# A change to a kernel

A Trainium2 kernel in raw Bass. Each change is traced through the code before it is run; then its result is given, and at the end why.

## The inputs

From the reference program:

~~~python
kernel_name = 'mk_cond_seq_d1_seqx_r4_b30a02'
~~~

The reference program's inputs, by name, type and shape:

~~~text
x: float32 [2, 1024, 256]
cond_1024: float32 [2, 256]
L0_cond_norm1_w: float32 [256]
L0_cond_film1_w: float32 [256, 512]
L0_cond_film1_b: float32 [512]
L0_cond_q_w: float32 [256, 256]
L0_cond_q_b: float32 [256]
L0_cond_k_w: float32 [256, 256]
L0_cond_k_b: float32 [256]
L0_cond_v_w: float32 [256, 256]
L0_cond_v_b: float32 [256]
L0_cond_proj_w: float32 [256, 256]
L0_cond_proj_b: float32 [256]
L0_cond_norm2_w: float32 [256]
L0_cond_film2_w: float32 [256, 512]
L0_cond_film2_b: float32 [512]
L0_cond_mlp_w1: float32 [256, 1024]
L0_cond_mlp_b1: float32 [1024]
L0_cond_mlp_w2: float32 [1024, 256]
L0_cond_mlp_b2: float32 [256]
~~~

## The kernel

This version passes the check below.

~~~python
from contextlib import ExitStack
import concourse.bass as bass
from concourse import mybir
F32 = mybir.dt.float32
F32R = mybir.dt.float32r
ALU = mybir.AluOpType
ACT = mybir.ActivationFunctionType
AX_X = mybir.AxisListType.X
ds = bass.ds
P = 128
HI, LO = 0, 1
PASSES = [(LO, HI), (HI, LO), (HI, HI)]
EPS = 1e-6
NORM, FB, QB, KB, VB, B1, CND = (0, 12), (2, 14), 6, 8, 10, 18, 26
NVEC = 30
def film_block_kernel(nc, x, vectors, rows, qk_weights, vp_weights, k_w, film1_wT, film2_wT, out_bias,
                      mlp_w1, mlp_w2, out):
    B, N, D = x.shape
    H = mlp_w1.shape[2]
    DT = D // P
    HT = H // P
    KT = N // P
    TILES = B * KT
    GT = 4
    GW = GT * P
    GROUPS = TILES // GT
    SCALE = float(D) ** -0.5
    EARLY = GT // 2 + 2
    VW = D + 2
    assert (B, D, GROUPS, TILES % 2, GW) == (2, 256, 4, 0, 512)
    KW = D + 1
    ctx = ExitStack()
    with ctx:
        def sb(name, shape, dt=F32):
            return ctx.enter_context(nc.sbuf_tensor(name, shape, dt))
        def sem(name):
            return ctx.enter_context(nc.semaphore(name))
        psum = ctx.enter_context(nc.psum_tensor("psum", [P, 8, 512], F32))
        x_rows = sb("x_rows", [P, TILES, D])
        hT = sb("hT", [P, 2, DT, B * N], F32R)
        G_all = sb("G_all", [P, TILES, 2, DT, P], F32R)
        V_all = sb("V_all", [P, TILES, 2, D], F32R)
        w1 = sb("w1", [P, 2, DT, H], F32R)
        w2 = sb("w2", [P, 2, HT, D], F32R)
        raw = sb("raw", [P, DT * (3 * D + KW + 4 * D)])
        probs = sb("probs", [P, 2, N])
        probsT = sb("probsT", [P, 2, 2, KT, P], F32R)
        g_tile = sb("g_tile", [P, 2, 2, DT, P], F32R)
        xn = sb("xn", [P, GT, D])
        h_full = sb("h_full", [P, DT, GW])
        ident = sb("ident", [P, P])
        vcol = sb("vcol", [P, NVEC])
        add_row = sb("add_row", [P, 2, D])
        coef = sb("coef", [P, 2, 2 * DT, B])
        film_sum = sb("film_sum", [P, 2, 2 * DT, B])
        coef_tmp = sb("coef_tmp", [P, 2, DT, B])
        small = sb("small", [P, 8])
        sumsq = sb("sumsq", [P, 2 * TILES])
        meansq = sb("meansq", [P, 2 * TILES])
        rstd = sb("rstd", [P, 2 * TILES])
        power = sb("power", [P, GT])
        key_term = sb("key_term", [P, TILES])
        row_max = sb("row_max", [P, TILES])
        true_max = sb("true_max", [P, TILES])
        exp_bias = sb("exp_bias", [P, TILES])
        row_sum = sb("row_sum", [P, TILES])
        row_inv = sb("row_inv", [P, TILES])
        at = [0]
        def weight(width):
            part = raw[:, at[0]:at[0] + DT * width]
            at[0] += DT * width
            return part.rearrange("p (t n) -> p t n", t=DT)
        wqT, wkT, wvT, wp = weight(D), weight(KW), weight(D), weight(D)
        QK_END, VP_END = DT * (D + KW), at[0]
        film_wT = [weight(2 * D).rearrange("p t n -> p (t n)").rearrange("p (k d) -> p k d", d=D) for _ in range(2)]
        w1_raw, w2_raw = raw[:, 0:DT * H], raw[:, VP_END:VP_END + HT * D]
        flat_probs = probs[:, :, :].rearrange("p a n -> p (a n)")
        bv_wide = flat_probs[:, 0:DT * P].rearrange("p (t n) -> p t n", t=DT)
        wk = flat_probs[:, 256:256 + DT * D].rearrange("p (t n) -> p t n", t=DT)
        wide_rows = flat_probs[:, 768:768 + (B + 2) * D].rearrange("p (r n) -> p r n", n=D)
        gelu_full = flat_probs[:, 0:1024].rearrange("p (a n) -> p a n", a=2)
        gelu = G_all[:, :, :, :, :].rearrange("p t a d n -> p (t a d n)").rearrange(
            "p (m a n) -> p m a n", m=HT, a=2)
        flat_probsT = probsT[:, :, :, :, :].rearrange("p a s k n -> p (a s k n)")
        qk_w = flat_probsT[:, 0:2 * DT * D].rearrange("p (a t n) -> p a t n", a=2, t=DT)
        vp_w = flat_probsT[:, 2 * DT * D:2 * DT * (D + VW)].rearrange(
            "p (a t n) -> p a t n", a=2, t=DT)
        w1_flat = w1[:, :, :, :].rearrange("p a t n -> p a (t n)")
        w2_flat = w2[:, :, :, :].rearrange("p a t n -> p a (t n)")
        def bank(i, w=512):
            return psum[:, i, 0:w]
        vec_in, wqk_in, wvp_in, rows_in, mlp_in = map(sem, ("vec_in", "wqk_in", "wvp_in", "rows_in", "mlp_in"))
        film_in = [sem("film1_in"), sem("film2_in")]
        x_in = [sem(f"x_in{g}") for g in range(GROUPS)]
        g_in = [sem("g_in_even"), sem("g_in_odd")]
        stored = sem("stored")
        zeroed, ident_ready, ones_ready = sem("zeroed"), sem("ident_ready"), sem("ones_ready")
        k_in, wide_in, film_sums = sem("k_in"), sem("wide_in"), sem("film_sums")
        coef_tmp_ready, coef_ready = sem("coef_tmp_ready"), sem("coef_ready")
        qk_done, qk_hi, qk_ready = sem("qk_done"), sem("qk_hi"), sem("qk_ready")
        vp_done, vp_hi, vp_ready = sem("vp_done"), sem("vp_hi"), sem("vp_ready")
        bias_ready = sem("bias_ready")
        wide_ready, addrow_done, addrow_ready = sem("wide_ready"), sem("addrow_done"), sem("addrow_ready")
        mlp_hi, mlp_ready = sem("mlp_hi"), sem("mlp_ready")
        sq_done, mean_done, rstd_done, xn_done = map(sem, ("sq_done", "mean_done", "rstd_done", "xn_done"))
        xT_done, h_hi, h_ready = sem("xT_done"), sem("h_hi"), sem("h_ready")
        G_done, G_hi, G_ready = sem("G_done"), sem("G_hi"), sem("G_ready")
        V_done, V_hi, V_ready = sem("V_done"), sem("V_hi"), sem("V_ready")
        scores_done, max_done, true_max_done, exp_bias_ready = map(
            sem, ("scores_done", "max_done", "true_max_done", "exp_bias_ready"))
        exp_done, probs_turned, probsT_hi, probsT_ready = map(
            sem, ("exp_done", "probs_turned", "probsT_hi", "probsT_ready"))
        inv_done, attn_done, residual_ready, rows_done = map(
            sem, ("inv_done", "attn_done", "residual_ready", "rows_done"))
        hidden_done, gelu_done, gelu_ready, mlp_done = map(
            sem, ("hidden_done", "gelu_done", "gelu_ready", "mlp_done"))
        x_v = x.rearrange("b (p t) n -> p b t n", t=KT)
        out_v = out.rearrange("b (p t) n -> b t p n", t=KT)
        block = ctx.enter_context(nc.Block())
        @block.sync
        def _(sp):
            def load(dst, src, done):
                sp.dma_start(dst, src).then_inc(done, 16)
            def load_x(g):
                b, t = divmod(g * GT, KT)
                load(x_rows[:, g * GT:(g + 1) * GT, :], x_v[:, b, t:t + GT, :], x_in[g])
            load_x(0)
            load(vcol[:, :], vectors, vec_in)
            load(wide_rows, rows.partition_broadcast(P), wide_in)
            load(film_wT[0], film1_wT, film_in[0])
            load(raw[:, 0:QK_END], qk_weights, wqk_in)
            load(wk, k_w, k_in)
            load_x(1)
            load(raw[:, QK_END:VP_END], vp_weights, wvp_in)
            load_x(2)
            load(film_wT[1], film2_wT, film_in[1])
            load(add_row[:, :, :], out_bias.partition_broadcast(P), rows_in)
            load_x(3)
            sp.wait_ge(addrow_done, 1)
            load(w1_raw.rearrange("p (t n) -> p t n", t=DT), mlp_w1, mlp_in)
            sp.wait_ge(coef_ready, 2)
            load(w2_raw.rearrange("p (t n) -> p t n", t=HT), mlp_w2, mlp_in)
            def load_g(t, parity):
                sp.dma_start(g_tile[:, parity, :, :, :].bitcast(F32), G_all[:, ds(t, 1), :, :, :].bitcast(F32)
                             ).then_inc(g_in[parity], 16)
            sp.wait_ge(G_ready, DT)
            load_g(0, 0)
            load_g(1, 1)
            sp.wait_ge(G_ready, DT * GROUPS)
            with sp.Fori(0, TILES // 2 - 1) as i:
                for parity in range(2):
                    sp.wait_ge(scores_done, i * 2 + (parity + 1))
                    load_g(i * 2 + (2 + parity), parity)
            with sp.Fori(0, B) as b:
                for t in range(KT):
                    sp.wait_ge(rows_done, b * KT + (TILES + t + 1))
                    sp.dma_start(out_v[ds(b, 1), t, :, :].rearrange("b p n -> (b p) n"),
                                 x_rows[:, ds(b * KT + t, 1), :].rearrange("p t n -> p (t n)")
                                 ).then_inc(stored, 16)
            sp.wait_ge(stored, 16 * TILES)
        @block.gpsimd
        def _(pool):
            pool.memset(ident[:, :], 0.0).then_inc(zeroed, 1)
            pool.memset(power[:, :], -0.5).then_inc(ones_ready, 1)
            pool.wait_ge(zeroed, 1)
            pool.affine_select(out=ident[:, :], in_=ident[:, :], compare_op=ALU.not_equal, fill=1.0,
                               base=0, pattern=[[-1, P]], channel_multiplier=1).then_inc(ident_ready, 1)
            pool.wait_ge(ones_ready, 1)
            def inverse_rms(n):
                cols = ds(n * GT, GT)
                pool.wait_ge(sq_done, n + 1)
                pool.tensor_scalar(meansq[:, cols], sumsq[:, cols], 1.0 / D, EPS, ALU.mult, ALU.add
                                   ).then_inc(mean_done, 1)
                pool.wait_ge(mean_done, n + 1)
                pool.tensor_tensor(rstd[:, cols], meansq[:, cols], power[:, :], ALU.pow).then_inc(rstd_done, 1)
            for g in range(GROUPS):
                inverse_rms(g)
            pool.wait_ge(addrow_ready, 1)
            pool.wait_ge(xn_done, GROUPS)
            with pool.Fori(0, TILES) as t:
                row = x_rows[:, ds(t, 1), :].rearrange("p t n -> p (t n)")
                pool.tensor_tensor(row, row, add_row[:, 0, :], ALU.add).then_inc(residual_ready, 1)
            pool.wait_ge(mlp_in, 32)
            for src, dst in ((w1_raw, w1_flat), (w2_raw, w2_flat)):
                for c in range(0, 2048, 512):
                    s = slice(c, c + 512)
                    pool.tensor_scalar(dst[:, HI, s], src[:, s], 1.0, 0.0, ALU.mult, ALU.add).then_inc(mlp_hi, 1)
            for n, (src, dst) in enumerate(((w1_raw, w1_flat), (w2_raw, w2_flat))):
                pool.wait_ge(mlp_hi, 4 * (n + 1))
                for c in range(0, 2048, 512):
                    s = slice(c, c + 512)
                    pool.tensor_tensor(dst[:, LO, s], src[:, s], dst[:, HI, s].bitcast(F32), ALU.subtract
                                       ).then_inc(mlp_ready, 1)
            for g in range(GROUPS):
                inverse_rms(g + GROUPS)
                pool.wait_ge(xn_done, g + (GROUPS + 1))
                for j in range(GT):
                    row = x_rows[:, ds(g * GT + j, 1), :].rearrange("p t n -> p (t n)")
                    pool.tensor_tensor(row, row, add_row[:, 1, :], ALU.add).then_inc(residual_ready, 1)
        @block.scalar
        def _(act):
            def squares(g):
                act.wait_ge(x_in[g], 16)
                for j in range(GT):
                    t = g * GT + j
                    last = act.activation(V_all[:, t, 0, :], x_rows[:, t, :], ACT.Square,
                                          accum_out=sumsq[:, t:t + 1])
                last.then_inc(sq_done, 1)
            def columns(n, which, b, tokens):
                act.wait_ge(xT_done, n + 1)
                for d in range(DT):
                    for dst in (h_full[:, d, :], hT[:, HI, d, tokens]):
                        act.activation(dst, bank(d), ACT.Identity, bias=coef[:, which, DT + d, b],
                                       scale=coef[:, which, d, b]).then_inc(h_hi, 1)
            squares(0)
            for i in range(DT):
                act.wait_ge(qk_done, i + 1)
                act.copy(qk_w[:, HI, i, :], bank(4 + i, D)).then_inc(qk_hi, 1)
                for k in range(2):
                    act.copy(vp_w[:, HI, i, D + k:D + k + 1], bank(4 + i)[:, D:D + 1]).then_inc(qk_hi, 1)
            squares(1)
            def group_parts(g):
                for d in range(DT):
                    act.wait_ge(G_done, DT * g + d + 1)
                    act.activation(G_all[:, g * GT:(g + 1) * GT, HI, d, :],
                                   bank(2 + d).rearrange("p (t n) -> p t n", t=GT), ACT.Identity,
                                   bias=small[:, d:d + 1]).then_inc(G_hi, 1)
                for j in range(GT):
                    act.wait_ge(V_done, GT * g + j + 1)
                    act.copy(V_all[:, g * GT + j, HI, :], bank(4 + j, D)).then_inc(V_hi, 1)
            act.wait_ge(coef_ready, 1)
            columns(0, 0, slice(0, 1), slice(0, GW))
            act.wait_ge(vp_done, 1)
            act.copy(vp_w[:, HI, :, 0:D], bank(6).rearrange("p (t n) -> p t n", t=DT)).then_inc(vp_hi, 1)
            squares(2)
            for g in range(1, GROUPS):
                act.wait_ge(h_ready, DT * g)
                columns(g, 0, slice(g // 2, g // 2 + 1), slice(g * GW, (g + 1) * GW))
                if g == 1:
                    act.wait_ge(bias_ready, DT + 1)
                    squares(3)
                group_parts(g - 1)
            group_parts(GROUPS - 1)
            def exp(t, parity):
                act.wait_ge(exp_bias_ready, t + 1)
                act.activation(probs[:, parity, :], psum[:, 2 * parity:2 * parity + 2, :].rearrange("p a n -> p (a n)"),
                               ACT.Exp, bias=exp_bias[:, ds(t, 1)], scale=SCALE,
                               accum_out=row_sum[:, ds(t, 1)]).then_inc(exp_done, 1)
            def turned_hi(t, parity):
                for half in range(2):
                    act.wait_ge(probs_turned, t * 2 + (half + 1))
                    act.copy(probsT[:, parity, HI, 4 * half:4 * half + 4, :].rearrange("p k n -> p (k n)"),
                             bank(4 + half)).then_inc(probsT_hi, 1)
            def tile_pair(i):
                for k in (1, 2):
                    turned_hi(i * 2 + (k - 1), (k - 1) % 2)
                    exp(i * 2 + (k + 1), (k + 1) % 2)
            def squares_after(g):
                act.wait_ge(rows_done, g * GT + GT)
                act.wait_ge(xT_done, g + GROUPS)
                for j in range(GT):
                    last = act.activation(xn[:, j, :], x_rows[:, ds(g * GT + j, 1), :].rearrange("p t n -> p (t n)"),
                                          ACT.Square, accum_out=sumsq[:, ds(g * GT + (TILES + j), 1)])
                last.then_inc(sq_done, 1)
            def columns_after(g):
                act.wait_ge(h_ready, g * DT + DT * GROUPS)
                columns(g + GROUPS, 1, ds(g // 2, 1), ds(g * GW, GW))
            exp(0, 0)
            exp(1, 1)
            with act.Fori(0, EARLY) as i:
                tile_pair(i)
            squares_after(0)
            with act.Fori(EARLY, TILES // 2 - 1) as i:
                tile_pair(i)
            turned_hi(TILES - 2, 0)
            columns_after(0)
            turned_hi(TILES - 1, 1)
            def gelu_tile(g, m):
                n = g * HT + m
                act.wait_ge(hidden_done, n + 1)
                if m >= 2:
                    act.wait_ge(gelu_ready, n - 1)
                for dst in (gelu_full[:, m % 2, :], gelu[:, m, HI, :]):
                    act.activation(dst, bank(2 + m % 2), ACT.Gelu, bias=vcol[:, B1 + m:B1 + m + 1]
                                   ).then_inc(gelu_done, 1)
            def mlp(g, more):
                for m in range(HT):
                    gelu_tile(g, m)
                    if more and m == 1:
                        squares_after(g + 1)
                    if more and m == 5:
                        columns_after(g + 1)
            with act.Fori(0, GROUPS - 1) as g:
                mlp(g, True)
            mlp(GROUPS - 1, False)
        @block.vector
        def _(dve):
            dve.wait_ge(vec_in, 16)
            dve.wait_ge(ident_ready, 1)
            for d in range(DT):
                dve.tensor_scalar(bv_wide[:, d, :], ident[:, :], 0.0, vcol[:, VB + d:VB + d + 1], ALU.mult, ALU.add
                                  ).then_inc(wide_ready, 1)
            def film_products(f, kinds, place):
                for k in kinds:
                    for b in range(B):
                        dve.tensor_tensor_reduce(place(k * B + b), film_wT[f][:, k, :], wide_rows[:, b, :], 1.0, 0.0,
                                                 ALU.mult, ALU.add, film_sum[:, f, k, b:b + 1]).then_inc(film_sums, 1)
            def coefficients(f):
                dve.wait_ge(film_sums, 2 * DT * B * (f + 1))
                for d in range(DT):
                    dve.tensor_scalar(coef_tmp[:, f, d, :], film_sum[:, f, d, :],
                                      vcol[:, FB[f] + d:FB[f] + d + 1], 1.0, ALU.add, ALU.add
                                      ).then_inc(coef_tmp_ready, 1)
                    k = DT + d
                    dve.tensor_scalar(coef[:, f, k, :], film_sum[:, f, k, :],
                                      vcol[:, FB[f] + k:FB[f] + k + 1], None, ALU.add)
                dve.wait_ge(coef_tmp_ready, DT * (f + 1))
                for d in range(DT):
                    last = dve.tensor_scalar(coef[:, f, d, :], coef_tmp[:, f, d, :],
                                             vcol[:, NORM[f] + d:NORM[f] + d + 1], None, ALU.mult)
                last.then_inc(coef_ready, 1)
            def normed_rows(n, t):
                dve.wait_ge(rstd_done, n + 1)
                for j in range(GT):
                    last = dve.tensor_scalar(xn[:, j, :], x_rows[:, ds(t + j, 1), :].rearrange("p t n -> p (t n)"),
                                             rstd[:, ds(n * GT + j, 1)], None, ALU.mult)
                last.then_inc(xn_done, 1)
            def low_columns(n, tokens):
                for d in range(DT):
                    dve.wait_ge(h_hi, n * (2 * DT) + (2 * d + 2))
                    dve.tensor_tensor(hT[:, LO, d, tokens], h_full[:, d, :], hT[:, HI, d, tokens].bitcast(F32),
                                      ALU.subtract).then_inc(h_ready, 1)
            dve.wait_ge(wide_in, 16)
            dve.wait_ge(film_in[0], 16)
            film_products(0, range(2 * DT), lambda n: G_all[:, n, LO, :, :].rearrange("p t n -> p (t n)"))
            coefficients(0)
            normed_rows(0, 0)
            for i in range(DT):
                dve.wait_ge(qk_hi, 3 * i + 3)
                dve.tensor_tensor(qk_w[:, LO, i, :], bank(4 + i, D), qk_w[:, HI, i, :].bitcast(F32), ALU.subtract
                                  ).then_inc(qk_ready, 1)
                for k in range(2):
                    dve.tensor_tensor(vp_w[:, LO, i, D + k:D + k + 1], bank(4 + i)[:, D:D + 1],
                                      vp_w[:, HI, i, D + k:D + k + 1].bitcast(F32), ALU.subtract
                                      ).then_inc(qk_ready, 1)
            dve.wait_ge(k_in, 16)
            bq, bk = wide_rows[:, B, :], wide_rows[:, B + 1, :]
            for n, (a, b) in enumerate([(wk[:, j, :], bq) for j in range(DT)] + [(bk, bq)]):
                dve.tensor_tensor_reduce(G_all[:, n, HI, :, :].rearrange("p t n -> p (t n)"), a, b, 1.0, 0.0,
                                         ALU.mult, ALU.add, small[:, n:n + 1]).then_inc(bias_ready, 1)
            dve.wait_ge(xT_done, 1)
            normed_rows(1, GT)
            low_columns(0, slice(0, GW))
            dve.wait_ge(vp_hi, 1)
            dve.tensor_tensor(vp_w[:, LO, :, 0:D], bank(6).rearrange("p (t n) -> p t n", t=DT),
                              vp_w[:, HI, :, 0:D].bitcast(F32), ALU.subtract).then_inc(vp_ready, 1)
            dve.wait_ge(addrow_done, 1)
            dve.wait_ge(rows_in, 16)
            dve.tensor_tensor(add_row[:, 0, :], bank(7, D), add_row[:, 0, :], ALU.add).then_inc(addrow_ready, 1)
            dve.wait_ge(film_in[1], 16)
            film_products(1, range(DT), lambda n: V_all[:, TILES // 2 + n, LO, :])
            dve.wait_ge(bias_ready, DT + 1)
            def group_parts(g):
                for d in range(DT):
                    dve.wait_ge(G_hi, DT * g + d + 1)
                    dve.scalar_tensor_tensor(out=G_all[:, g * GT:(g + 1) * GT, LO, d, :],
                                             in0=bank(2 + d).rearrange("p (t n) -> p t n", t=GT),
                                             scalar=small[:, d:d + 1],
                                             in1=G_all[:, g * GT:(g + 1) * GT, HI, d, :].bitcast(F32),
                                             op0=ALU.add, op1=ALU.subtract).then_inc(G_ready, 1)
                for j in range(GT):
                    t = g * GT + j
                    dve.wait_ge(V_hi, t + 1)
                    dve.tensor_scalar(key_term[:, t:t + 1], bank(4 + j)[:, D:D + 1], small[:, 2:3], None, ALU.add)
                    dve.tensor_tensor(V_all[:, t, LO, :], bank(4 + j, D), V_all[:, t, HI, :].bitcast(F32),
                                      ALU.subtract).then_inc(V_ready, 1)
            for g in range(1, GROUPS):
                low_columns(g, slice(g * GW, (g + 1) * GW))
                if g + 1 < GROUPS:
                    dve.wait_ge(xT_done, g + 1)
                    normed_rows(g + 1, (g + 1) * GT)
                if g == 1:
                    film_products(1, range(DT, 2 * DT), lambda n: V_all[:, TILES // 2 + n, LO, :])
                    coefficients(1)
                group_parts(g - 1)
            group_parts(GROUPS - 1)
            def row_maximum(t, parity):
                col = ds(t, 1)
                dve.wait_ge(scores_done, t + 1)
                dve.reduce_max(row_max[:, col], psum[:, 2 * parity:2 * parity + 2, :].rearrange("p a n -> p (a n)"),
                               AX_X).then_inc(max_done, 1)
                dve.wait_ge(max_done, t + 1)
                dve.tensor_tensor(true_max[:, col], row_max[:, col], key_term[:, col], ALU.add
                                  ).then_inc(true_max_done, 1)
                dve.wait_ge(true_max_done, t + 1)
                dve.tensor_scalar(exp_bias[:, col], true_max[:, col], key_term[:, col], -SCALE,
                                  ALU.subtract, ALU.mult).then_inc(exp_bias_ready, 1)
            def turned_lo(t, parity):
                for half in range(2):
                    dve.wait_ge(probsT_hi, t * 2 + (half + 1))
                    k = slice(4 * half, 4 * half + 4)
                    dve.tensor_tensor(probsT[:, parity, LO, k, :].rearrange("p k n -> p (k n)"), bank(4 + half),
                                      probsT[:, parity, HI, k, :].rearrange("p k n -> p (k n)").bitcast(F32),
                                      ALU.subtract).then_inc(probsT_ready, 1)
            def add_attention(t, parity):
                col = ds(t, 1)
                dve.wait_ge(attn_done, t + 1)
                dve.reciprocal(row_inv[:, col], row_sum[:, col]).then_inc(inv_done, 1)
                dve.wait_ge(inv_done, t + 1)
                dve.wait_ge(residual_ready, t + 1)
                row = x_rows[:, col, :].rearrange("p t n -> p (t n)")
                dve.scalar_tensor_tensor(out=row, in0=bank(6 + parity, D), scalar=row_inv[:, col], in1=row,
                                         op0=ALU.mult, op1=ALU.add).then_inc(rows_done, 1)
            def tile_pair(i):
                for k in (1, 2):
                    turned_lo(i * 2 + (k - 1), (k - 1) % 2)
                    row_maximum(i * 2 + (k + 1), (k + 1) % 2)
                    add_attention(i * 2 + (k - 1), (k - 1) % 2)
            row_maximum(0, 0)
            row_maximum(1, 1)
            with dve.Fori(0, EARLY + 1) as i:
                tile_pair(i)
            normed_rows(GROUPS, 0)
            with dve.Fori(EARLY + 1, TILES // 2 - 1) as i:
                tile_pair(i)
            turned_lo(TILES - 2, 0)
            add_attention(TILES - 2, 0)
            low_columns(GROUPS, slice(0, GW))
            turned_lo(TILES - 1, 1)
            add_attention(TILES - 1, 1)
            def gelu_low(g, m):
                n = g * HT + m
                dve.wait_ge(gelu_done, n * 2 + 2)
                dve.tensor_tensor(gelu[:, m, LO, :], gelu_full[:, m % 2, :], gelu[:, m, HI, :].bitcast(F32),
                                  ALU.subtract).then_inc(gelu_ready, 1)
            def mlp(g, more):
                for m in range(HT):
                    gelu_low(g, m)
                    if more and m == 2:
                        normed_rows(g + (GROUPS + 1), g * GT + GT)
                    if more and m == 6:
                        low_columns(g + (GROUPS + 1), ds(g * GW + GW, GW))
                for j in range(GT):
                    dve.wait_ge(mlp_done, g * GT + (j + 1))
                    dve.wait_ge(residual_ready, g * GT + (TILES + j + 1))
                    row = x_rows[:, ds(g * GT + j, 1), :].rearrange("p t n -> p (t n)")
                    dve.tensor_tensor(row, bank(4 + j, D), row, ALU.add).then_inc(rows_done, 1)
            with dve.Fori(0, GROUPS - 1) as g:
                mlp(g, True)
            mlp(GROUPS - 1, False)
        @block.tensor
        def _(pe):
            def transpose_rows(n):
                pe.wait_ge(xn_done, n + 1)
                for d in range(DT):
                    for j in range(GT):
                        last = pe.transpose(bank(d)[:, j * P:(j + 1) * P], xn[:, j, d * P:(d + 1) * P], ident[:, :])
                last.then_inc(xT_done, 1)
            def split_matmul(dst, stationary, moving, tiles):
                n = len(tiles) * len(PASSES)
                for a, b in PASSES:
                    for k in tiles:
                        n -= 1
                        last = pe.matmul(dst, stationary(a, k), moving(b, k),
                                         start=(n == len(tiles) * len(PASSES) - 1), stop=(n == 0))
                return last
            def project_g(g):
                pe.wait_ge(h_ready, DT * (g + 1))
                if g > 0:
                    pe.wait_ge(G_ready, DT * g)
                s = slice(g * GW, (g + 1) * GW)
                for j in range(DT):
                    split_matmul(bank(2 + j), lambda a, k: qk_w[:, a, k, j * P:(j + 1) * P],
                                 lambda b, k: hT[:, b, k, s], range(DT)).then_inc(G_done, 1)
            def project_v(g):
                for j in range(GT):
                    if g > 0:
                        pe.wait_ge(V_ready, GT * (g - 1) + j + 1)
                    t = g * GT + j
                    split_matmul(bank(4 + j, VW), lambda a, k: hT[:, a, k, t * P:(t + 1) * P],
                                 lambda b, k: vp_w[:, b, k, :], range(DT)).then_inc(V_done, 1)
            pe.wait_ge(wqk_in, 16)
            for i in range(DT):
                for e in range(DT):
                    last = pe.matmul(bank(4 + i, KW), wqT[:, e, i * P:(i + 1) * P], wkT[:, e, :],
                                     start=(e == 0), stop=(e == DT - 1))
                last.then_inc(qk_done, 1)
            pe.wait_ge(ident_ready, 1)
            transpose_rows(0)
            pe.wait_ge(wvp_in, 16)
            for i in range(DT):
                for e in range(DT):
                    last = pe.matmul(bank(6)[:, i * D:(i + 1) * D], wvT[:, e, i * P:(i + 1) * P], wp[:, e, :],
                                     start=(e == 0), stop=(e == DT - 1))
            last.then_inc(vp_done, 1)
            pe.wait_ge(wide_ready, DT)
            for e in range(DT):
                last = pe.matmul(bank(7, D), bv_wide[:, e, :], wp[:, e, :], start=(e == 0), stop=(e == DT - 1))
            last.then_inc(addrow_done, 1)
            for g in range(GROUPS):
                if g + 1 < GROUPS:
                    pe.wait_ge(h_hi, 2 * DT * (g + 1))
                    transpose_rows(g + 1)
                if g == 0:
                    pe.wait_ge(qk_ready, 3 * DT)
                project_g(g)
                if g == 0:
                    pe.wait_ge(vp_ready, 1)
                    pe.wait_ge(addrow_ready, 1)
                project_v(g)
            def scores(t, parity, b):
                for half in range(2):
                    last = split_matmul(bank(2 * parity + half), lambda a, k: g_tile[:, parity, a, k, :],
                                        lambda s, k: hT[:, s, k, ds(b * N + half * 512, 512)], range(DT))
                last.then_inc(scores_done, 1)
            def transpose_probs(t, parity):
                pe.wait_ge(exp_done, t + 1)
                for half in range(2):
                    for j in range(4):
                        k = 4 * half + j
                        last = pe.transpose(bank(4 + half)[:, j * P:(j + 1) * P], probs[:, parity, k * P:(k + 1) * P],
                                            ident[:, :])
                    last.then_inc(probs_turned, 1)
            def attention(t, parity, b):
                n = 0
                for half in range(2):
                    pe.wait_ge(probsT_ready, t * 2 + (half + 1))
                    for k in range(4 * half, 4 * half + 4):
                        for a, s in PASSES:
                            last = pe.matmul(bank(6 + parity, D), probsT[:, parity, a, k, :],
                                             V_all[:, ds(b * KT + k, 1), s, :].rearrange("p t n -> p (t n)"),
                                             start=(n == 0), stop=(n == KT * len(PASSES) - 1))
                            n += 1
                last.then_inc(attn_done, 1)
            pe.wait_ge(G_ready, DT * GROUPS)
            pe.wait_ge(g_in[0], 16)
            scores(0, 0, 0)
            pe.wait_ge(g_in[1], 16)
            scores(1, 1, 0)
            pe.wait_ge(V_ready, TILES)
            transpose_probs(0, 0)
            with pe.Fori(0, TILES // 2 - 1) as i:
                for k in (1, 2):
                    nxt, now = (k + 1) % 2, k % 2
                    pe.wait_ge(g_in[nxt], (i * 2 + (k + 1)) // 2 * 16 + 16)
                    scores(None, nxt, (i * 2 + (k + 1)) // KT)
                    attention(i * 2 + (k - 1), nxt, (i * 2 + (k - 1)) // KT)
                    transpose_probs(i * 2 + k, now)
            def hidden(g, m):
                n = g * HT + m
                if m >= 2:
                    pe.wait_ge(gelu_done, n * 2 - 2)
                split_matmul(bank(2 + m % 2), lambda a, k: w1[:, a, k, m * P:(m + 1) * P],
                             lambda b, k: hT[:, b, k, ds(g * GW, GW)], range(DT)).then_inc(hidden_done, 1)
            def project_hidden(g, m):
                pe.wait_ge(gelu_ready, g * HT + (m + 1))
                for j in range(GT):
                    for n, (a, b) in enumerate(PASSES):
                        last = pe.matmul(bank(4 + j, D), gelu[:, m, a, j * P:(j + 1) * P], w2[:, b, m, :],
                                         start=(m == 0 and n == 0), stop=(m == HT - 1 and n == len(PASSES) - 1))
                    if m == HT - 1:
                        last.then_inc(mlp_done, 1)
            def mlp(g, more, started=0):
                pe.wait_ge(h_ready, g * DT + DT * (GROUPS + 1))
                for m in range(HT):
                    if m >= started:
                        hidden(g, m)
                    if more and m == 4:
                        transpose_rows(g + (GROUPS + 1))
                    if m == 2:
                        pe.wait_ge(rows_done, g * GT + TILES)
                    if m >= 2:
                        project_hidden(g, m - 2)
                project_hidden(g, HT - 2)
                project_hidden(g, HT - 1)
            transpose_rows(GROUPS)
            attention(TILES - 2, 0, 1)
            transpose_probs(TILES - 1, 1)
            pe.wait_ge(mlp_ready, 8)
            pe.wait_ge(h_ready, DT * (GROUPS + 1))
            hidden(0, 0)
            hidden(0, 1)
            attention(TILES - 1, 1, 1)
            mlp(0, True, started=2)
            with pe.Fori(1, GROUPS - 1) as g:
                mlp(g, True)
            mlp(GROUPS - 1, False)
def laid_out(x, cond_1024, **w):
    import numpy as np
    w = {k.removeprefix("L0_cond_"): np.asarray(v) for k, v in w.items()}
    def by_partition(a):
        return np.ascontiguousarray(a.reshape(-1, P, a.shape[1]).transpose(1, 0, 2))
    def side_by_side(*arrays):
        return np.ascontiguousarray(np.concatenate([by_partition(a).reshape(P, -1) for a in arrays], axis=1))
    wk_bk = np.concatenate([w["k_w"].T, w["k_b"].reshape(-1, 1)], axis=1)
    vectors = [w[n] for n in ("norm1_w", "film1_b", "q_b", "k_b", "v_b", "norm2_w", "film2_b", "mlp_b1")]
    vectors = np.concatenate([v.reshape(-1, P) for v in (*vectors, np.asarray(cond_1024))], axis=0)
    return {
        "x": np.ascontiguousarray(x),
        "vectors": np.ascontiguousarray(vectors.T),
        "rows": np.concatenate([np.asarray(cond_1024), w["q_b"][None], w["k_b"][None]], axis=0),
        "qk_weights": side_by_side(w["q_w"].T, wk_bk),
        "vp_weights": side_by_side(w["v_w"].T, w["proj_w"]),
        "k_w": by_partition(w["k_w"]),
        "film1_wT": by_partition(w["film1_w"].T),
        "film2_wT": by_partition(w["film2_w"].T),
        "out_bias": np.stack([w["proj_b"], w["mlp_b2"]]),
        "mlp_w1": by_partition(w["mlp_w1"]),
        "mlp_w2": by_partition(w["mlp_w2"]),
    }
def kernel(**inputs):
    import concourse.bacc as _bacc
    from concourse import mybir as _mybir
    from concourse.bass_utils import run_bass_kernel_spmd as _run
    nc = _bacc.Bacc("TRN2", target_bir_lowering=False, num_devices=1)
    arrays, args = {}, []
    for name, a in laid_out(**inputs).items():
        arrays[f"in_{name}_dram"] = a
        args.append(nc.dram_tensor(f"in_{name}_dram", a.shape, _mybir.dt.from_np(a.dtype), kind="ExternalInput").ap())
    shape = arrays["in_x_dram"].shape
    args.append(nc.dram_tensor("out_0_dram", shape, _mybir.dt.float32, kind="ExternalOutput").ap())
    film_block_kernel(nc, *args)
    r = _run(nc, [arrays], core_ids=[0])
    return r.results[0]["out_0_dram"]
~~~

## The check

Each version is built for the chip and then run in the instruction-level simulator with its race detector on. The run must end, and the outputs must be finite and agree with the reference within bounds. A version can fail by a data race, a semaphore race, a deadlock, NaN or inf, wrong values, a read of memory that it has not written, or a refusal by the build. The simulator fills memory that was never written with NaN and refuses most reads of bytes that still belong to an earlier tile.

## Change 1, to the kernel above

~~~diff
--- before.py
+++ after.py
@@ -51,9 +51,8 @@
         ident = sb("ident", [P, P])
         vcol = sb("vcol", [P, NVEC])
         add_row = sb("add_row", [P, 2, D])
-        coef = sb("coef", [P, 2, 2 * DT, B])
-        film_sum = sb("film_sum", [P, 2, 2 * DT, B])
-        coef_tmp = sb("coef_tmp", [P, 2, DT, B])
+        coef = sb("coef", [P, 2, B, 2 * DT])
+        film_sum = sb("film_sum", [P, 2, B, 2 * DT])
         small = sb("small", [P, 8])
         sumsq = sb("sumsq", [P, 2 * TILES])
         meansq = sb("meansq", [P, 2 * TILES])
@@ -96,7 +95,7 @@
         stored = sem("stored")
         zeroed, ident_ready, ones_ready = sem("zeroed"), sem("ident_ready"), sem("ones_ready")
         k_in, wide_in, film_sums = sem("k_in"), sem("wide_in"), sem("film_sums")
-        coef_tmp_ready, coef_ready = sem("coef_tmp_ready"), sem("coef_ready")
+        shift_ready, coef_ready = sem("shift_ready"), sem("coef_ready")
         qk_done, qk_hi, qk_ready = sem("qk_done"), sem("qk_hi"), sem("qk_ready")
         vp_done, vp_hi, vp_ready = sem("vp_done"), sem("vp_hi"), sem("vp_ready")
         bias_ready = sem("bias_ready")
@@ -126,11 +125,12 @@
                 load(x_rows[:, g * GT:(g + 1) * GT, :], x_v[:, b, t:t + GT, :], x_in[g])
             load_x(0)
             load(vcol[:, :], vectors, vec_in)
-            load(wide_rows, rows.partition_broadcast(P), wide_in)
+            load(wide_rows[:, 0:B, :], rows[0:B, :].partition_broadcast(P), wide_in)
             load(film_wT[0], film1_wT, film_in[0])
             load(raw[:, 0:QK_END], qk_weights, wqk_in)
+            load_x(1)
             load(wk, k_w, k_in)
-            load_x(1)
+            load(wide_rows[:, B:B + 2, :], rows[B:B + 2, :].partition_broadcast(P), k_in)
             load(raw[:, QK_END:VP_END], vp_weights, wvp_in)
             load_x(2)
             load(film_wT[1], film2_wT, film_in[1])
@@ -138,7 +138,7 @@
             load_x(3)
             sp.wait_ge(addrow_done, 1)
             load(w1_raw.rearrange("p (t n) -> p t n", t=DT), mlp_w1, mlp_in)
-            sp.wait_ge(coef_ready, 2)
+            sp.wait_ge(coef_ready, 2 * B)
             load(w2_raw.rearrange("p (t n) -> p t n", t=HT), mlp_w2, mlp_in)
             def load_g(t, parity):
                 sp.dma_start(g_tile[:, parity, :, :, :].bitcast(F32), G_all[:, ds(t, 1), :, :, :].bitcast(F32)
@@ -210,9 +210,11 @@
                 act.wait_ge(xT_done, n + 1)
                 for d in range(DT):
                     for dst in (h_full[:, d, :], hT[:, HI, d, tokens]):
-                        act.activation(dst, bank(d), ACT.Identity, bias=coef[:, which, DT + d, b],
-                                       scale=coef[:, which, d, b]).then_inc(h_hi, 1)
+                        act.activation(dst, bank(d), ACT.Identity, bias=coef[:, which, b, DT + d],
+                                       scale=coef[:, which, b, d]).then_inc(h_hi, 1)
             squares(0)
+            act.wait_ge(coef_ready, 1)
+            columns(0, 0, slice(0, 1), slice(0, GW))
             for i in range(DT):
                 act.wait_ge(qk_done, i + 1)
                 act.copy(qk_w[:, HI, i, :], bank(4 + i, D)).then_inc(qk_hi, 1)
@@ -228,13 +230,12 @@
                 for j in range(GT):
                     act.wait_ge(V_done, GT * g + j + 1)
                     act.copy(V_all[:, g * GT + j, HI, :], bank(4 + j, D)).then_inc(V_hi, 1)
-            act.wait_ge(coef_ready, 1)
-            columns(0, 0, slice(0, 1), slice(0, GW))
             act.wait_ge(vp_done, 1)
             act.copy(vp_w[:, HI, :, 0:D], bank(6).rearrange("p (t n) -> p t n", t=DT)).then_inc(vp_hi, 1)
             squares(2)
             for g in range(1, GROUPS):
                 act.wait_ge(h_ready, DT * g)
+                act.wait_ge(coef_ready, B)
                 columns(g, 0, slice(g // 2, g // 2 + 1), slice(g * GW, (g + 1) * GW))
                 if g == 1:
                     act.wait_ge(bias_ready, DT + 1)
@@ -286,9 +287,9 @@
             def mlp(g, more):
                 for m in range(HT):
                     gelu_tile(g, m)
-                    if more and m == 1:
+                    if more and m == 0:
                         squares_after(g + 1)
-                    if more and m == 5:
+                    if more and m == 4:
                         columns_after(g + 1)
             with act.Fori(0, GROUPS - 1) as g:
                 mlp(g, True)
@@ -296,29 +297,19 @@
         @block.vector
         def _(dve):
             dve.wait_ge(vec_in, 16)
-            dve.wait_ge(ident_ready, 1)
-            for d in range(DT):
-                dve.tensor_scalar(bv_wide[:, d, :], ident[:, :], 0.0, vcol[:, VB + d:VB + d + 1], ALU.mult, ALU.add
-                                  ).then_inc(wide_ready, 1)
-            def film_products(f, kinds, place):
-                for k in kinds:
-                    for b in range(B):
-                        dve.tensor_tensor_reduce(place(k * B + b), film_wT[f][:, k, :], wide_rows[:, b, :], 1.0, 0.0,
-                                                 ALU.mult, ALU.add, film_sum[:, f, k, b:b + 1]).then_inc(film_sums, 1)
-            def coefficients(f):
-                dve.wait_ge(film_sums, 2 * DT * B * (f + 1))
-                for d in range(DT):
-                    dve.tensor_scalar(coef_tmp[:, f, d, :], film_sum[:, f, d, :],
-                                      vcol[:, FB[f] + d:FB[f] + d + 1], 1.0, ALU.add, ALU.add
-                                      ).then_inc(coef_tmp_ready, 1)
-                    k = DT + d
-                    dve.tensor_scalar(coef[:, f, k, :], film_sum[:, f, k, :],
-                                      vcol[:, FB[f] + k:FB[f] + k + 1], None, ALU.add)
-                dve.wait_ge(coef_tmp_ready, DT * (f + 1))
-                for d in range(DT):
-                    last = dve.tensor_scalar(coef[:, f, d, :], coef_tmp[:, f, d, :],
-                                             vcol[:, NORM[f] + d:NORM[f] + d + 1], None, ALU.mult)
-                last.then_inc(coef_ready, 1)
+            def film_products(f, b, place):
+                for k in range(2 * DT):
+                    dve.tensor_tensor_reduce(place(b * 2 * DT + k), film_wT[f][:, k, :], wide_rows[:, b, :], 1.0, 0.0,
+                                             ALU.mult, ALU.add, film_sum[:, f, b, k:k + 1]).then_inc(film_sums, 1)
+            def coefficients(f, b):
+                n = f * B + b + 1
+                dve.wait_ge(film_sums, 2 * DT * n)
+                dve.tensor_tensor(coef[:, f, b, :], film_sum[:, f, b, :], vcol[:, FB[f]:FB[f] + 2 * DT], ALU.add
+                                  ).then_inc(shift_ready, 1)
+                dve.wait_ge(shift_ready, n)
+                dve.scalar_tensor_tensor(out=coef[:, f, b, 0:DT], in0=coef[:, f, b, 0:DT], scalar=1.0,
+                                         in1=vcol[:, NORM[f]:NORM[f] + DT], op0=ALU.add, op1=ALU.mult
+                                         ).then_inc(coef_ready, 1)
             def normed_rows(n, t):
                 dve.wait_ge(rstd_done, n + 1)
                 for j in range(GT):
@@ -330,11 +321,18 @@
                     dve.wait_ge(h_hi, n * (2 * DT) + (2 * d + 2))
                     dve.tensor_tensor(hT[:, LO, d, tokens], h_full[:, d, :], hT[:, HI, d, tokens].bitcast(F32),
                                       ALU.subtract).then_inc(h_ready, 1)
+            def g_place(part):
+                return lambda n: G_all[:, n, part, :, :].rearrange("p t n -> p (t n)")
+            normed_rows(0, 0)
             dve.wait_ge(wide_in, 16)
             dve.wait_ge(film_in[0], 16)
-            film_products(0, range(2 * DT), lambda n: G_all[:, n, LO, :, :].rearrange("p t n -> p (t n)"))
-            coefficients(0)
-            normed_rows(0, 0)
+            film_products(0, 0, g_place(LO))
+            coefficients(0, 0)
+            dve.wait_ge(ident_ready, 1)
+            for d in range(DT):
+                dve.tensor_scalar(bv_wide[:, d, :], ident[:, :], 0.0, vcol[:, VB + d:VB + d + 1], ALU.mult, ALU.add
+                                  ).then_inc(wide_ready, 1)
+            low_columns(0, slice(0, GW))
             for i in range(DT):
                 dve.wait_ge(qk_hi, 3 * i + 3)
                 dve.tensor_tensor(qk_w[:, LO, i, :], bank(4 + i, D), qk_w[:, HI, i, :].bitcast(F32), ALU.subtract
@@ -343,22 +341,21 @@
                     dve.tensor_tensor(vp_w[:, LO, i, D + k:D + k + 1], bank(4 + i)[:, D:D + 1],
                                       vp_w[:, HI, i, D + k:D + k + 1].bitcast(F32), ALU.subtract
                                       ).then_inc(qk_ready, 1)
-            dve.wait_ge(k_in, 16)
-            bq, bk = wide_rows[:, B, :], wide_rows[:, B + 1, :]
-            for n, (a, b) in enumerate([(wk[:, j, :], bq) for j in range(DT)] + [(bk, bq)]):
-                dve.tensor_tensor_reduce(G_all[:, n, HI, :, :].rearrange("p t n -> p (t n)"), a, b, 1.0, 0.0,
-                                         ALU.mult, ALU.add, small[:, n:n + 1]).then_inc(bias_ready, 1)
             dve.wait_ge(xT_done, 1)
             normed_rows(1, GT)
-            low_columns(0, slice(0, GW))
             dve.wait_ge(vp_hi, 1)
             dve.tensor_tensor(vp_w[:, LO, :, 0:D], bank(6).rearrange("p (t n) -> p t n", t=DT),
                               vp_w[:, HI, :, 0:D].bitcast(F32), ALU.subtract).then_inc(vp_ready, 1)
+            dve.wait_ge(k_in, 32)
+            bq, bk = wide_rows[:, B, :], wide_rows[:, B + 1, :]
+            for n, (a, b) in enumerate([(wk[:, j, :], bq) for j in range(DT)] + [(bk, bq)]):
+                dve.tensor_tensor_reduce(g_place(HI)(n), a, b, 1.0, 0.0,
+                                         ALU.mult, ALU.add, small[:, n:n + 1]).then_inc(bias_ready, 1)
             dve.wait_ge(addrow_done, 1)
             dve.wait_ge(rows_in, 16)
             dve.tensor_tensor(add_row[:, 0, :], bank(7, D), add_row[:, 0, :], ALU.add).then_inc(addrow_ready, 1)
-            dve.wait_ge(film_in[1], 16)
-            film_products(1, range(DT), lambda n: V_all[:, TILES // 2 + n, LO, :])
+            film_products(0, 1, g_place(LO))
+            coefficients(0, 1)
             dve.wait_ge(bias_ready, DT + 1)
             def group_parts(g):
                 for d in range(DT):
@@ -379,10 +376,11 @@
                 if g + 1 < GROUPS:
                     dve.wait_ge(xT_done, g + 1)
                     normed_rows(g + 1, (g + 1) * GT)
-                if g == 1:
-                    film_products(1, range(DT, 2 * DT), lambda n: V_all[:, TILES // 2 + n, LO, :])
-                    coefficients(1)
                 group_parts(g - 1)
+                if g < 1 + B:
+                    dve.wait_ge(film_in[1], 16)
+                    film_products(1, g - 1, lambda n: V_all[:, TILES // 2 + n, LO, :])
+                    coefficients(1, g - 1)
             group_parts(GROUPS - 1)
             def row_maximum(t, parity):
                 col = ds(t, 1)
@@ -433,21 +431,26 @@
                 dve.wait_ge(gelu_done, n * 2 + 2)
                 dve.tensor_tensor(gelu[:, m, LO, :], gelu_full[:, m % 2, :], gelu[:, m, HI, :].bitcast(F32),
                                   ALU.subtract).then_inc(gelu_ready, 1)
-            def mlp(g, more):
-                for m in range(HT):
-                    gelu_low(g, m)
-                    if more and m == 2:
-                        normed_rows(g + (GROUPS + 1), g * GT + GT)
-                    if more and m == 6:
-                        low_columns(g + (GROUPS + 1), ds(g * GW + GW, GW))
+            def finished_rows(g):
                 for j in range(GT):
                     dve.wait_ge(mlp_done, g * GT + (j + 1))
                     dve.wait_ge(residual_ready, g * GT + (TILES + j + 1))
                     row = x_rows[:, ds(g * GT + j, 1), :].rearrange("p t n -> p (t n)")
                     dve.tensor_tensor(row, bank(4 + j, D), row, ALU.add).then_inc(rows_done, 1)
-            with dve.Fori(0, GROUPS - 1) as g:
-                mlp(g, True)
-            mlp(GROUPS - 1, False)
+            def mlp(g, before, more):
+                for m in range(HT):
+                    gelu_low(g, m)
+                    if before and m == 1:
+                        finished_rows(g - 1)
+                    if more and m == 2:
+                        normed_rows(g + (GROUPS + 1), g * GT + GT)
+                    if more and m == 5:
+                        low_columns(g + (GROUPS + 1), ds(g * GW + GW, GW))
+            mlp(0, False, True)
+            with dve.Fori(1, GROUPS - 1) as g:
+                mlp(g, True, True)
+            mlp(GROUPS - 1, True, False)
+            finished_rows(GROUPS - 1)
         @block.tensor
         def _(pe):
             def transpose_rows(n):
@@ -479,14 +482,14 @@
                     t = g * GT + j
                     split_matmul(bank(4 + j, VW), lambda a, k: hT[:, a, k, t * P:(t + 1) * P],
                                  lambda b, k: vp_w[:, b, k, :], range(DT)).then_inc(V_done, 1)
+            pe.wait_ge(ident_ready, 1)
+            transpose_rows(0)
             pe.wait_ge(wqk_in, 16)
             for i in range(DT):
                 for e in range(DT):
                     last = pe.matmul(bank(4 + i, KW), wqT[:, e, i * P:(i + 1) * P], wkT[:, e, :],
                                      start=(e == 0), stop=(e == DT - 1))
                 last.then_inc(qk_done, 1)
-            pe.wait_ge(ident_ready, 1)
-            transpose_rows(0)
             pe.wait_ge(wvp_in, 16)
             for i in range(DT):
                 for e in range(DT):
@@ -560,19 +563,20 @@
                                          start=(m == 0 and n == 0), stop=(m == HT - 1 and n == len(PASSES) - 1))
                     if m == HT - 1:
                         last.then_inc(mlp_done, 1)
-            def mlp(g, more, started=0):
-                pe.wait_ge(h_ready, g * DT + DT * (GROUPS + 1))
+            def mlp(g, before, more):
                 for m in range(HT):
-                    if m >= started:
+                    if before or m >= 2:
+                        if m == 0:
+                            pe.wait_ge(h_ready, g * DT + DT * (GROUPS + 1))
                         hidden(g, m)
-                    if more and m == 4:
+                    if more and m == 3:
                         transpose_rows(g + (GROUPS + 1))
                     if m == 2:
                         pe.wait_ge(rows_done, g * GT + TILES)
                     if m >= 2:
                         project_hidden(g, m - 2)
-                project_hidden(g, HT - 2)
-                project_hidden(g, HT - 1)
+                    elif before:
+                        project_hidden(g - 1, HT - 2 + m)
             transpose_rows(GROUPS)
             attention(TILES - 2, 0, 1)
             transpose_probs(TILES - 1, 1)
@@ -581,10 +585,12 @@
             hidden(0, 0)
             hidden(0, 1)
             attention(TILES - 1, 1, 1)
-            mlp(0, True, started=2)
+            mlp(0, False, True)
             with pe.Fori(1, GROUPS - 1) as g:
-                mlp(g, True)
-            mlp(GROUPS - 1, False)
+                mlp(g, True, True)
+            mlp(GROUPS - 1, True, False)
+            for m in (HT - 2, HT - 1):
+                project_hidden(GROUPS - 1, m)
 def laid_out(x, cond_1024, **w):
     import numpy as np
     w = {k.removeprefix("L0_cond_"): np.asarray(v) for k, v in w.items()}
~~~

### Trace

1. Hunks in order.
 - `coef` and `film_sum` become [P,2,B,2·DT], and `coef_tmp` goes.
 - `coef_tmp_ready` becomes `shift_ready`.
 - SP splits `wide_rows` into rows 0..1 (`wide_in`) and rows 2..3 (`k_in`), and moves `load_x(1)`. The w2 load waits `coef_ready` 2·B = 4.
 - ACT: `coef` indexing changes. `columns(0)` moves before the qk copies, with `coef_ready` 1 there and B later. In the MLP, `squares_after` moves to m==0 and `columns_after` to m==4.
 - DVE: products and coefficients run per b, the prologue is reordered, and the scratch places change. `finished_rows(g-1)` runs in the next group at m==1, and `low_columns` moves to m==5.
 - PE: `transpose_rows(0)` comes first. In the MLP, transposes move to m==3, and the last two `project_hidden` of a group move to m = 0, 1 of the next.

2. Are the new coefficients the same numbers? `vcol[:, FB[f]:FB[f] + 2 * DT]` is columns 2..5 or 14..17, which are film1_b and film2_b. The add gives sum+bias for all four columns. After `shift_ready` n, the second op forms (v+1)·norm in columns 0..1. Columns 2..3 keep the shift. Increments to `shift_ready` are one per call, n = 1, 2, 3, 4 in the order (0,0), (0,1), (1,0), (1,1). `film_sums` waits are 4, 8, 12, 16. The values agree. `coef[:, which, b, d]` with a one-wide b is [P,1], legal as scale and bias.

3. Is any input read too early? `k_in` receives two DMAs of 16, and DVE waits 32, the full sum, so both have landed before `wk`, bq and bk are read. `film_products(0, 0)` reads wide row 0 after `wide_in` 16. `normed_rows(0,0)` waits `rstd_done` 1, which follows `squares(0)` and therefore `x_in[0]`.

4. Does scratch collide? `g_place(LO)` uses tiles 0..7 LO, written later only by DVE after `film_sums` waits. `g_place(HI)` uses tiles 0..2 HI; ACT writes them in `group_parts(0)` after `bias_ready` 3. V scratch is tiles 8..11 LO at g=1 and 12..15 at g=2, and the real V LO of those tiles comes at `group_parts(2)` and `group_parts(3)`. `squares` uses part 0, which is HI. The w2 load over `film_wT` waits `coef_ready` 4, after both filters. `exp` overwriting `wide_rows` waits `exp_bias_ready`, behind all DVE products.

5. Does the prologue deadlock? PE needs xn 1 (DVE, from pool, from `squares(0)`), then transposes. ACT `columns(0)` needs `coef_ready` 1, which DVE gives before `low_columns(0)`. PE runs qk without waiting on either. ACT then copies qk, does `squares(1)`, and copies vp. DVE's `vp_hi`, `addrow_done`, `k_in` and `rows_in` waits all have sources that do not need `coefficients(0, 1)`. ACT's `coef_ready` 2 at g=1 is met by that call. Banks 4..7 are reused by `project_v(0)` after `qk_ready` 6, `vp_ready` and `addrow_ready`. This part runs through.

6. MLP order on PE, from g=0. `mlp(0, False, True)` starts at m=2 and ends with m=7: `hidden(0,7)`, then `project_hidden(0,5)`. Then g=1, m=0: wait `h_ready` 12, `hidden(1,0)`, `project_hidden(0,6)`; m=1: `hidden(1,1)`, `project_hidden(0,7)`; m=2: wait `rows_done` 20, and so on. DVE's `finished_rows(0)` at m==1 waits `mlp_done` 1..4, given by `project_hidden(0,7)`, which needs only `gelu_ready` 8. So there is no cycle there.

7. Transposes at m==3 wait `xn_done` 6, from DVE at m==2, from squares at ACT m==0. `low_columns` at m==5 needs columns at ACT m==4, which needs those transposes. All precede the PE wait at the next group's m=0. The reuse of banks 0 and 1 is covered by the `h_ready` wait of the current group.

8. What frees bank 2 for `hidden(1,0)`? In `hidden`, the wait is `if m >= 2: pe.wait_ge(gelu_done, n * 2 - 2)`, unchanged, so m=0 and m=1 have none. Formerly `project_hidden(g, HT - 1)` ran before the next group's `hidden`, and its `pe.wait_ge(gelu_ready, g * HT + (m + 1))` = 8 proved tiles 0..7 consumed. That wait now comes after `hidden(1,0)` and `hidden(1,1)`.

9. Remaining waits before `hidden(1,0)`: `hidden(0,7)` waited `gelu_done` 12, meaning both activations of tiles 0..5. `project_hidden(0,5)` waited `gelu_ready` 6, tiles 0..5. `h_ready` 12 is `low_columns(5)`, which DVE issues after `gelu_low(0,5)` and which needs `h_hi` from ACT's `columns_after(1)`, placed after gelu tile 4. None of these covers tile 6. `gelu_tile(0,6)` reads `bank(2 + m % 2)` = bank 2 twice, on ACT. `hidden(1,0)` writes bank 2 on PE. Nothing orders the read before the write.

10. The same holds at m=1: `hidden(1,1)` writes bank 3. Before it PE has `project_hidden(0,6)`, waiting `gelu_ready` 7, which covers tile 6 but not the read of bank 3 by `gelu_tile(0,7)`. The Trainium skill's PSUM page says TensorE and ScalarE must not touch one bank and quadrant together, and that the hardware does not stall them. `gelu_full` is exposed as well: `gelu_tile(1,0)` has no `gelu_ready` wait, and `hidden_done` 9 no longer implies `gelu_low(0,6)` has read slot 0.

11. Could timing hide it? Tile 6 may often be finished while PE runs `hidden(0,7)` and `project_hidden(0,5)`, but a detector that goes by semaphore order finds no edge. The loop repeats the gap for g=2 and at the last group.

12. Forecast: the prologue and coefficient rewrite hold, and no wait cycle or semaphore miscount appears. The lost `gelu_ready` 8 ahead of the next group's first two `hidden` calls leaves PE's write of banks 2 and 3 unordered with ACT's reads, and `gelu_full` writes unordered with DVE's reads. A data race should be reported first.

Verdict before the run: it fails with a data race (chance of passing: 5 in 100).

### Result

The version failed with a data race.

~~~text
PsumBankConflict: PSUM bank conflict (core 0): PE WRITE(psum) and the earlier Activation READ(psum) both use PSUM bank 2, partitions 0-31, and nothing orders them: the earlier instruction is Activation instruction #141 and engine PE is only synchronized with Activation instructions through #139.
Prior Instruction I-740 : ACT Activation out=[dt.float32r@G_all_set+6144:[[8192, 128], [1, 512]]] in=[dt.float32@psum_set+1024:[[4096, 128], [1, 512]], dt.float32@vcol_set+24:[[30, 128], [1, 1]], 1, 0] func=ActivationFunctionType.Gelu  update:S[gelu_done]++1
Current Instruction I-2429 :  PE Matmult out=[dt.float32@psum_set+1024:[[4096, 128], [1, 512]]] in=[dt.float32r@hT_set:R[PE_tmp_2427][[8192, 128], [1, 512]], dt.float32r@w1_set+2048:[[4096, 128], [1, 128]]] start_tensor_calc=True stop_tensor_calc=False tile_size=(128, 128) tile_position=(0, 0) 
~~~

## Trying a fix

Steps 8 to 10 found it: PE's write of bank 2 is `hidden(1,0)`, and Activation #141 belongs to `gelu_tile(0,6)`, beyond the ordered #139. The repair tried here orders both early `hidden` calls after the earlier bank reads and `gelu_full` reads; `gelu_ready` covers both.

~~~diff
--- before.py
+++ after.py
@@ -569,4 +569,6 @@
                         if m == 0:
                             pe.wait_ge(h_ready, g * DT + DT * (GROUPS + 1))
+                        if m < 2:
+                            pe.wait_ge(gelu_ready, g * HT + m - 1)
                         hidden(g, m)
                     if more and m == 3:
~~~

For g=1 the waits are 7 and 8, so tiles 6 and 7 have been read by ACT and DVE; `hidden_done` 9 and 10 carry that order to ACT's next `gelu_full` writes. DVE reaches both counts without the next group's PE work, so no cycle arises. `hidden(0,0)` and `hidden(0,1)` are called outside `mlp`. A later fault, hidden by the early stop, is the remaining risk and looks small. Chance of passing: 92 in 100.

The patched version passed the check.

The pass shows that, with the added waits, the check finds no unordered pair; the patched version was not run on a chip. The patch cures the fault. It gives up the overlap of `hidden(1,0)` with `gelu_low(0,6)`, since the bank alone needs `gelu_done` 14. Another place would be `gelu_done` in `hidden` plus `gelu_ready` in `gelu_tile`, with ACT's first group taken out of its loop.

## Why change 1 failed

The deciding rule is that accesses by two engines to one PSUM bank and quadrant must be ordered. The Trainium skill's PSUM page says that an overlap in time raises an error and can corrupt reads; an early matmul also overwrites Gelu's input, so results on a chip can be wrong. How often was not measured. Before the change, `project_hidden(g, HT - 1)` ran ahead of the next group's `hidden` calls, and its `gelu_ready` wait protected them.

The trace in hindsight. Steps 8 and 9 decided it, and the message names the pair that they predict. Step 4 is wrong in one detail: tiles 0..7 LO of `G_all` are not written later only by DVE, because `gelu[:, m, HI, :]` is a view of tile 2m of `G_all`, so ACT's Gelu writes reach tiles 0, 2, 4 and 6. Those writes wait on `hidden_done`, which follows the DVE products, so no collision comes of it.

The second fault in step 10, `gelu_full` slot 0 rewritten by `gelu_tile(1,0)` before `gelu_low(0,6)` is known to have read it, follows from the code, but the message does not name it. The patched version closes it through PE: the new wait precedes the matmuls whose `hidden_done` ACT awaits. The bank 3 case at m=1 is likewise unnamed and gets the same wait. The failing run stopped in the MLP; the patched version keeps the prologue rewrite of steps 2 to 5, so the simulator accepts it.

To carry over. When a call that holds waits is moved later on its engine, as here past a group boundary, list those waits and check which buffers and PSUM banks they guarded for the instructions that now come before them, especially where a guard such as `if m >= 2` skips the wait.
